# A change to a kernel

A Trainium2 kernel in raw Bass. Each change is traced through the code before it is run; then its result is given, and at the end why.

## The inputs

From the reference program:

~~~python
kernel_name = 'mk_xattn_ffn_d2_seqx_r4_d2b562'
~~~

The reference program's inputs, by name, type and shape:

~~~text
x: float32 [16, 128, 256]
ctx_1024: float32 [16, 128, 256]
L0_xattn_Wq: float32 [256, 256]
L0_xattn_Wk: float32 [256, 256]
L0_xattn_Wv: float32 [256, 256]
L0_xattn_Wo: float32 [256, 256]
L0_ffn_ln1_g: float32 [256]
L0_ffn_ln1_b: float32 [256]
L0_ffn_w1: float32 [1024, 256]
L0_ffn_b1: float32 [1024]
L0_ffn_ln2_g: float32 [1024]
L0_ffn_ln2_b: float32 [1024]
L0_ffn_w2: float32 [256, 1024]
L0_ffn_b2: float32 [256]
L1_xattn_ifgate_w: float32 [16, 768]
L1_xattn_ifgate_b: float32 [16]
L1_xattn_outnorm_w: float32 [256]
L1_ffn_weight: float32 [256, 256]
L1_ffn_gate_w: float32 [8, 256]
L1_ffn_lora_U: float32 [8, 16, 256]
L1_ffn_lora_V: float32 [8, 256, 16]
~~~

## The kernel

This version passes the check below. Parts that the changes do not touch are left out, as marked.

~~~python
from contextlib import ExitStack
import concourse.bass as bass
from concourse import mybir
F32 = mybir.dt.float32
BF16 = mybir.dt.bfloat16
ALU = mybir.AluOpType
ACT = mybir.ActivationFunctionType
AX_X = mybir.AxisListType.X
NB, S, D = 16, 128, 256
KC = D // 128
H0, DH0 = 16, 16
H1, DH1 = 8, 32
F = 1024
FC = F // 128
E, R = 8, 16
ER = E * R
NM = D + ER + E
EPS = 1e-5
MAGIC = 12582912.0
PARTS = 3
STACK = 6 * DH0
LOADED = 7 * 16
STORED = 2 * 16
GP = 2
NG = NB // GP
class Turn:
    def __init__(self, b, slot, used):
        self.b, self.slot, self.used = b, slot, used
def peeled(t, n, unroll, stages):
    return [Turn(b, b % unroll, b // unroll) if 0 <= b < n else None for b in range(t, t - stages, -1)]
def pipeline(eng, n, unroll, stages, turn, head=4, first=0, tail=True):
    for t in range(first, n + stages - 1 if tail else n):
        turn(*peeled(t, n, unroll, stages))
def done(eng, sem, at, count, per=1, extra=0):
    if isinstance(at.b, int) and per * (at.b + count) + extra <= 0:
        return
    eng.wait_ge(sem, (at.b + count) * per + extra)
class Chain:
    def __init__(self, eng, sem, per):
        self.eng, self.sem, self.per = eng, sem, per
    def start(self, at):
        self.base, self.n = at.b * self.per, 0
    def mark(self, ins):
        self.n += 1
        ins.then_inc(self.sem, 1)
        return self.base + self.n
    def link(self, ins):
        self.eng.wait_ge(self.sem, self.mark(ins))
    def end(self):
        assert self.n == self.per, (self.n, self.per)
def build(nc, A):
    ctx = ExitStack()
    with ctx:
        def sb(name, shape, dt=F32):
            return ctx.enter_context(nc.sbuf_tensor(name, shape, dt))
        def sem(name):
            return ctx.enter_context(nc.semaphore(name))
        scr_q = nc.dram_tensor("scr_q", [NG, PARTS, GP, 128, KC * S], BF16, kind="Internal").ap()
        scr_k = nc.dram_tensor("scr_k", [NG, PARTS, GP, 128, KC * S], BF16, kind="Internal").ap()
        X = sb("X", [128, NB, D])
        CTXT = sb("CTXT", [128, KC, NB * S])
        QT = sb("QT", [128, KC, NB * S])
        wqk = sb("wqk", [128, KC, 2 * D]); wvo = sb("wvo", [128, KC, 2 * D])
        wq, wk = wqk[:, :, 0:D], wqk[:, :, D:2 * D]
        wv, wo = wvo[:, :, 0:D], wvo[:, :, D:2 * D]
        w1f = sb("w1f", [128, KC, F]); w2f = sb("w2f", [128, FC, D])
        w1q = sb("w1q", [128, KC, F], BF16); w2q = sb("w2q", [128, FC, D], BF16)
        wg = sb("wg", [128, 2 * KC + KC, 2 * H1])
        wd = sb("wd", [128, KC, NM]); wlv = sb("wlv", [ER, D])
        rows = sb("rows", [128, 4 * D + 2 * H1 + 3 * F])
        ln1g, ln1b, b2r, gain = [rows[:, i * D:(i + 1) * D] for i in range(4)]
        ln2g, ln2b, b1r = [rows[:, 4 * D + i * F:4 * D + (i + 1) * F] for i in range(3)]
        gbias = rows[:, 4 * D + 3 * F:]
        identf = sb("identf", [128, 128]); identb = sb("identb", [128, 128], BF16)
        upper = sb("upper", [128, 128]); maskb = sb("maskb", [128, 128], BF16)
        onesf = sb("onesf", [128, 128]); mhalf = sb("mhalf", [128, H1])
        sel = sb("sel", [128, PARTS, NB, 4, H1], BF16)
        rowsel = sb("rowsel", [128, 4 * H1], BF16)
        wabs = sb("wabs", [128, 2]); wmean = sb("wmean", [128, 2])
        wscale = sb("wscale", [128, 2])
        spare = sb("spare", [128, 2])
        st = [sb(f"st{i}", [128, 12]) for i in range(2)]
        mv = [sb(f"mv{i}", [128, GP, 2]) for i in range(2)]
        ve = [sb(f"ve{i}", [128, GP]) for i in range(2)]
        rs = [sb(f"rs{i}", [128, GP]) for i in range(2)]
        lnb = [sb(f"lnb{i}", [128, GP, D]) for i in range(2)]
        lnT = [sb(f"lnT{i}", [128, KC, GP * S]) for i in range(2)]
        qpart = [sb(f"qpart{i}", [128, PARTS, GP, KC * S], BF16) for i in range(2)]
        kpart = [sb(f"kpart{i}", [128, PARTS, GP, KC * S], BF16) for i in range(2)]
        rest = [sb(f"rest{i}", [128, KC * GP * S]) for i in range(2)]
# ... lines 91 to 99 left out
        PS = ctx.enter_context(nc.psum_tensor("PS", [128, 8, 512], F32))
# ... lines 101 to 121 left out
        def chunks(w):
            return w.rearrange("(c p) n -> p c n", p=128)
# ... lines 124 to 144 left out
        PRET = w1f[:].rearrange("p c n -> p (c n)")[0:2 * H1, :]
# ... lines 146 to 164 left out
        APARTS = sb("APARTS", [128, 4, S], BF16); MPARTS = sb("MPARTS", [128, 4, S], BF16)
        Mt = sb("Mt", [128, 128]); EM = sb("EM", [128, NB, H1])
        g = sem("g_vector_chain"); g_tp = sem("g_gates_transposed"); g_pre = sem("g_pre_ready")
        g_th = sem("g_tanh_ready"); g_act = sem("g_scalar_steps"); g_pe = sem("g_sums_ready")
        g_e = sem("g_u_less_one_ready"); g_sel = sem("g_parts_placed"); g_AP = sem("g_a_parts_ready")
        g_a = sem("g_a_parts_chain"); g_m = sem("g_max_parts_chain")
        vx2 = [sb(f"vx2{i}", [128, H1, 64]) for i in range(2)]
        dT = [lnT[i][:].rearrange("p c t -> p (c t)") for i in range(2)]
        smT = [lnb[i][:].rearrange("p c t -> p (c t)") for i in range(2)]
        yTc = sb("yTc", [128, 512]); yc = [sb(f"yc{i}", [128, H1, DH1 + 1]) for i in range(2)]; den = sb("den", [128, H1, 4])
        hd = [sb(f"hd{i}", [128, D]) for i in range(2)]
        hv = [hd[i][:].rearrange("p (h e) -> p h e", h=H1) for i in range(2)]
        hsq = [sb(f"hsq{i}", [128, D]) for i in range(2)]
        ms = [sb(f"ms{i}", [128, H1]) for i in range(2)]; rr = [sb(f"rr{i}", [128, H1]) for i in range(2)]
        c_ld = [sem(f"c_loaded{i}") for i in range(2)]
        c_z = sem("c_zeroed")
        c_arg = sem("c_log_d_ready"); c_s = sem("c_scores_ready"); c_d = sem("c_d_ready")
        c_sm = sem("c_weights_ready"); c_pv = sem("c_pv_done"); c_yT = sem("c_yT_ready")
        c_t4 = sem("c_y_transposed"); c_ch = sem("c_norm_chain")
        c_ms = sem("c_meansq_ready"); c_sq = sem("c_squares_ready"); c_y = sem("c_y_ready"); c_yg = sem("c_gained_ready")
        c_rr = sem("c_rrms_ready"); c_x = sem("c_x_updated"); c_hd = sem("c_heads_ready")
        nd = sb("nd", [128, D]); xT = sb("xT", [128, KC, S])
        smd = [sb(f"smd{i}", [128, 16]) for i in range(2)]; ginv = sb("ginv", [128, 1])
        eD = sb("eD", [128, E])
        esum = sb("esum", [128, 1])
        gt = sb("gt", [128, ER]); gtT = sb("gtT", [ER, S]); ngm = sb("ngm", [128, 1])
        outb = [rest[i][:, 0:D] for i in range(2)]
        d_c1 = sem("d_ln_chain"); d_w = sem("d_variance_ready"); d_r = sem("d_rstd_ready"); d_p = sem("d_power_ready")
        d_n = sem("d_ln_ready"); d_t = sem("d_ln_transposed"); d_xT = sem("d_xT_ready")
        d_m = sem("d_products_done"); d_mx = sem("d_gate_max_ready"); d_e = sem("d_gate_exp_ready")
        d_c2 = sem("d_gate_chain"); d_g = sem("d_gated_ready"); d_gt = sem("d_gated_transposed")
        d_gT = sem("d_gatedT_ready"); d_l = sem("d_lora_done"); d_o = sem("d_out_ready")
        d_st = [sem(f"d_stored{i}") for i in range(2)]
        block = ctx.enter_context(nc.Block())
        @block.sync
        def _(sp):
            def load_group(g):
                if g >= 4:
                    sp.wait_ge(p_ln, g - 3)
                    sp.wait_ge(p_k, g - 3)
                rows_g, cols_g = slice(g * GP, (g + 1) * GP), slice(g * GP * S, (g + 1) * GP * S)
                sp.dma_start(X[:, rows_g, :], x_v[:, rows_g, :]).then_inc(p_x[g % 4], 16)
                sp.dma_start(CTXT[:, :, cols_g], ctxT_v[:, :, cols_g]).then_inc(p_x[g % 4], 16)
            def load_weights(part):
# ... lines 209 to 212 left out
                elif part == 2:
                    sp.dma_start(w2f[:], chunks(A["w2T"])).then_inc(s_w12[1], 16)
                else:
                    sp.dma_start(wg[:], chunks(A["wg"])).then_inc(s_w, 16)
                    sp.dma_start(wd[:], chunks(A["wd"])).then_inc(s_w, 16)
                    sp.dma_start(wlv[:], A["loraV"]).then_inc(s_w, 16)
            def store_parts(g):
                sp.wait_ge(p_low, g + 1)
                sp.wait_ge(p_parts, g + 1)
                for buf, scr in ((qpart, scr_q), (kpart, scr_k)):
                    sp.dma_start(scr[g].rearrange("n j p x -> p (n j) x"),
                                 buf[g % 2][:].rearrange("p n j x -> p (n j) x")).then_inc(p_stored[g % 2], 16)
            def load_stacks(at):
# ... lines 226 to 231 left out
                q, k = qst[at.slot], kst[at.slot]
                qd, kd = [scr[at.used * 2 + at.slot // 2, :, at.slot % 2].rearrange("n (i h) x -> i n (h x)", i=DH0)
                          for scr in (scr_q, scr_k)]
                for dst, src in ((q[0:48], qd[:, 0:1].to_broadcast([DH0, 3, H0 * S])), (k[0:48], kd),
# ... lines 236 to 251 left out
            def turn_a(f, _b, _c):
                if f and not (isinstance(f.b, int) and f.b < 4):
                    if not isinstance(f.b, int) and f.slot == 0:
                        for i in range(2):
                            sp.wait_ge(p_stored[i], NG // 2 * STORED)
                    load_stacks(f)
                if f and isinstance(f.b, int) and 2 <= f.b < 6:
                    load_weights(f.b - 2)
            pipeline(sp, NB, 4, 3, turn_a, head=8)
            sp.wait_ge(c_z, 1)
            def load_c(at):
                done(sp, c_pv, at, -1)
                sp.dma_start(vx2[at.slot % 2][:, :, 0:DH1],
                             A["ctx"][at.b].rearrange("t (h e) -> t h e", h=H1)).then_inc(c_ld[at.slot % 2], 16)
            def store_out(at):
                sp.wait_ge(d_o, at.b + 1)
                sp.dma_start(A["out"][at.b], outb[at.slot % 2]).then_inc(d_st[at.slot % 2], 16)
            def turn_cd(n, _a, _b, _c, _e, d):
                if n:
                    load_c(n)
                if d:
                    store_out(d)
            pipeline(sp, NB, 4, 6, turn_cd)
            for i in range(2):
                sp.wait_ge(d_st[i], 16 * NB // 2)
        @block.gpsimd
        def _(pool):
            n = [0]
            def step(ins):
                n[0] += 1
                ins.then_inc(s_cc, 1)
                pool.wait_ge(s_cc, n[0])
            gp = nc.gpsimd
            step(gp.memset(mhalf[:], -0.5))
            step(gp.memset(identf[:], 0.0))
            step(gp.affine_select(out=identf[:], in_=identf[:], compare_op=ALU.not_equal, fill=1.0, base=0,
                                  pattern=[[-1, 128]], channel_multiplier=1))
            gp.memset(junk[:, 0:2], 0.0).then_inc(s_const, 1)
            pool.wait_ge(s_const, 1)
            def turn_p(f, _ln, _b):
                if f:
                    pool.wait_ge(p_ve, f.b + 1)
                    done(pool, p_ln, f, -1)
                    gp.tensor_tensor(rs[f.slot % 2][:], ve[f.slot % 2][:], mhalf[:, 0:GP], ALU.pow).then_inc(p_rs, 1)
            pipeline(pool, NG, 4, 3, turn_p)
            pool.wait_ge(p_rs, NG)
            for i in range(2):
                step(gp.memset(vx[i][:, :, DH0:32], 0.0))
                step(gp.memset(vx[i][:, :, DH0:DH0 + 1], 1.0))
            step(gp.memset(onesf[:], 1.0))
            step(gp.tensor_copy(identb[:], identf[:]))
            gp.memset(junk[:, 0:2], 0.0).then_inc(s_const, 1)
            pool.wait_ge(s_const, 2)
            step(gp.affine_select(out=upper[:], in_=onesf[:], compare_op=ALU.is_ge, fill=0.0, base=0,
                                  pattern=[[1, 128]], channel_multiplier=-1))
            step(gp.memset(maskb[:], 0.0))
            step(gp.affine_select(out=maskb[:], in_=maskb[:], compare_op=ALU.is_ge, fill=-30000.0, base=0,
                                  pattern=[[1, 128]], channel_multiplier=-1))
            step(gp.memset(sel[:], 0.0))
            for k in range(PARTS):
                step(gp.tensor_copy(sel[:, k, :, k, :], identf[:].rearrange("p (b h) -> p b h", b=NB)))
            step(gp.memset(rowsel[:], 0.0))
            for k in range(4):
                v = rowsel[:].rearrange("p (b h) -> p b h", b=4)
                step(gp.affine_select(out=v, in_=v, compare_op=ALU.not_equal, fill=1.0, base=-8 * k,
                                      pattern=[[-32, 4], [-1, H1]], channel_multiplier=1))
            for i in range(2):
                step(gp.memset(vx2[i][:, :, DH1:64], 1.0))
            gp.memset(junk[:, 0:2], 0.0).then_inc(c_z, 1)
            tq = [0]
            def tlink(ins):
                tq[0] += 1
                ins.then_inc(s_tq, 1)
                pool.wait_ge(s_tq, tq[0])
            def ternary_step(step):
                i = step // 3
                w, q = [t[:].rearrange("p c n -> p (c n)") for t in ((w1f, w1q), (w2f, w2q))[i]]
                if step == 0:
                    pool.wait_ge(s_wq, 3)
                if step % 3 == 0:
                    tlink(gp.tensor_scalar(w, w, wscale[:, i:i + 1], MAGIC, ALU.mult, ALU.add))
                elif step % 3 == 1:
                    tlink(gp.tensor_scalar(w, w, MAGIC, -1.0, ALU.subtract, ALU.max))
                else:
                    gp.tensor_scalar(q, w, 1.0, None, ALU.min).then_inc(s_tern, 1)
            def scale_rows(i):
                row, by = ((b1r, wscale[:, 0:1]), (ln2g, wmean[:, 1:2]), (ln2b, wmean[:, 1:2]))[i]
                tlink(gp.tensor_scalar(row, row, by, None, ALU.mult))
            def turn_a(_f, _b, _c, d):
                if d:
                    z = sm1[d.slot % 2]
                    pool.wait_ge(l_w, d.b + 1)
                    gp.tensor_tensor(z[:, 3:4], z[:, 2:3], mhalf[:, 0:1], ALU.pow).then_inc(l_r, 1)
                    if 3 <= d.b < 9:
                        ternary_step(d.b - 3)
                    elif 9 <= d.b < 12:
                        scale_rows(d.b - 9)
                    pool.wait_ge(l_c, d.b * 7 + 3)
                    gp.tensor_tensor(X[:, d.b, :], X[:, d.b, :], b2r, ALU.add).then_inc(l_xb, 1)
            pool.wait_ge(s_rows, 16)
            pipeline(pool, NB, 4, 4, turn_a, tail=False)
            def turn_b(tau, _a, _b, p, q, _c, _d, e, _f, _g):
                if q:
                    pool.wait_ge(b_n2, q.b + 1)
                    gp.tensor_tensor(n2[q.slot], n2[q.slot], ln2g, ALU.mult).then_inc(b_g2, 1)
                if p or e:
                    now, was = tau % 2, (tau - 1) % 2
                    pool.wait_ge(b_ve, tau - 1)
                    if tau > 3:
                        pool.wait_ge(b_n2, min(NB, tau - 3))
                    if tau > 7:
                        pool.wait_ge(b_n3, tau - 7)
                    gp.tensor_tensor(rs23[now][:], ve23[was][:], mhalf[:, 0:2], ALU.pow).then_inc(b_rs, 1)
                    pool.wait_ge(b_rs, tau - 1)
                    gp.tensor_tensor(sh23[now][:], nm23[was][:], rs23[now][:], ALU.mult).then_inc(b_sh, 1)
                if q:
                    pool.wait_ge(b_g2, q.b + 1)
                    gp.tensor_tensor(n2[q.slot], n2[q.slot], ln2b, ALU.add).then_inc(b_h2, 1)
            turn_a(*peeled(NB, NB, 4, 4))
            turn_b(2, *peeled(2, NB, 4, 9))
            turn_a(*peeled(NB + 1, NB, 4, 4))
            turn_a(*peeled(NB + 2, NB, 4, 4))
            for tau in range(3, NB + 8):
                turn_b(tau, *peeled(tau, NB, 4, 9))
            def turn_cd(_n, _a, b, c, _e, _d):
                if b:
                    pool.wait_ge(c_y, b.b + 1)
                    done(pool, c_x, b, -1)
                    gp.tensor_tensor(hv[b.slot % 2], yc[b.slot % 2][:, :, 0:DH1],
                                     gain.rearrange("p (h e) -> p h e", h=H1), ALU.mult).then_inc(c_yg, 1)
                if c:
                    z = smd[c.slot % 2]
                    pool.wait_ge(d_w, c.b + 1)
                    done(pool, d_n, c, -1)
                    gp.tensor_tensor(z[:, 3:4], z[:, 2:3], mhalf[:, 0:1], ALU.pow).then_inc(d_p, 1)
                    pool.wait_ge(d_p, c.b + 1)
                    gp.tensor_tensor(z[:, 5:6], z[:, 4:5], z[:, 3:4], ALU.mult).then_inc(d_r, 1)
                if b:
                    pool.wait_ge(c_ms, b.b + 1)
                    gp.tensor_tensor(rr[b.slot % 2][:], ms[b.slot % 2][:], mhalf[:], ALU.pow).then_inc(c_rr, 1)
            pipeline(pool, NB, 4, 6, turn_cd)
        @block.vector
        def _(dve):
            v = nc.vector
            def take_wait(i=0):
                v.memset(spare[:, i:i + 1], 0.0)
            c1 = Chain(dve, p_st, 2)
            def turn_p(f, a, b, c):
                def parts(at, n):
                    bank, buf = ((4, kpart), (2, qpart))[n]
                    return (PS[:, bank + at.slot % 2, :].rearrange("p (c j t) -> p j c t", c=KC, j=GP),
                            [buf[at.slot % 2][:, i].rearrange("p j (c t) -> p j c t", c=KC) for i in range(PARTS)],
                            rest[n][:].rearrange("p (j c t) -> p j c t", j=GP, c=KC))
                def part_low(n):
                    _product, flat, r4 = parts(c, n)
                    dve.wait_ge(p_mid, c.b * 2 + n + 1)
                    return v.tensor_tensor(flat[2], r4, flat[1], ALU.subtract)
                def part_rest(n):
                    product, flat, r4 = parts(b, n)
                    dve.wait_ge(p_hi, b.b * 2 + n + 1)
                    v.tensor_tensor(r4, product, flat[0], ALU.subtract).then_inc(p_rest, 1)
# ... lines 413 to 422 left out
                if f:
                    dve.wait_ge(p_x[f.slot], 32 * (f.used + 1))
                    c1.start(f)
                    v.bn_stats(st[f.slot % 2][:, 0:6], X[:, f.b * GP, :])
# ... lines 427 to 442 left out
            def wlink(ins):
                k[0] += 1
                ins.then_inc(s_wq, 1)
                dve.wait_ge(s_wq, k[0])
            def weight_means():
                dve.wait_ge(s_wtot, 1)
                wlink(v.tensor_scalar(wmean[:], PS[:, 7, 0:2], 1.0 / (D * F), 1e-5, ALU.mult, ALU.max))
                wlink(v.reciprocal(wscale[:], wmean[:]))
                wlink(v.tensor_scalar(least[:], wmean[:, 1:2], 1e-5, None, ALU.mult))
            def sum_weights():
                dve.wait_ge(s_rows, 16)
                dve.wait_ge(s_w, 16 * 3)
                wlink(v.tensor_scalar(gain, gain, 1.0, None, ALU.add))
                wlink(v.tensor_scalar(wlv[:], wlv[:], 1.0 / R, None, ALU.mult))
                wlink(v.tensor_tensor(wg[:, KC:2 * KC, :], wg[:, KC:2 * KC, :], wg[:, 2 * KC:3 * KC, :], ALU.add))
            cl = Chain(dve, l_c, 7)
            def take_max(f, hg):
                dve.wait_ge(a_s1, f.b * 4 + hg + 1)
                if hg == 0:
                    done(dve, a_s2, f, -1, 4)
                v.tensor_reduce(negm[f.slot % 2][:, 4 * hg:4 * hg + 4], PS[:, 2 + hg % 2, :].rearrange("p (h k) -> p h k", h=4),
                                AX_X, ALU.max, negate=True).then_inc(a_mx, 1)
            def normalise(c):
                y4 = PS[:, 6, :].rearrange("p (h e) -> p h e", h=H0)
# ... lines 467 to 470 left out
                v.tensor_tensor(yb[:].rearrange("p (h e) -> p h e", h=H0), y4[:, :, 0:DH0],
                                rl[:].unsqueeze(2).to_broadcast([128, H0, DH0]), ALU.mult).then_inc(a_y, 1)
            def update(c):
                dve.wait_ge(a_o, c.b + 1)
                v.tensor_tensor(X[:, c.b, :], PS[:, 7, 256:512], X[:, c.b, :], ALU.add).then_inc(a_x, 1)
            def ln1_stats(d):
                cl.start(d)
                z = sm1[d.slot % 2]
                dve.wait_ge(a_x, d.b + 1)
                done(dve, l_u, d, -1)
                take_wait()
                return cl.mark(v.bn_stats(z[:, 8:14], X[:, d.b, :]))
# ... lines 483 to 510 left out
            def turn_a(f, _b, c, d):
                if c:
                    normalise(c)
                    if c.b == 3:
                        weight_means()
                    if c.b == 9:
                        sum_weights()
                if f:
                    take_max(f, 0)
                    take_max(f, 1)
                if d:
                    bn = ln1_stats(d)
                if f:
                    take_max(f, 2)
                if d:
                    centred = ln1_centre(d, bn)
                if f:
                    take_max(f, 3)
                if d:
                    ln1_scale(d, centred)
                if c and c.b == NB - 2:
                    hidden(Turn(0, 0, 0))
                if c:
                    update(c)
# ... lines 535 to 557 left out
            def spreads(b, d, tau):
# ... lines 559 to 565 left out
                v.tensor_scalar(nm23[tau % 2][:], mv23[tau % 2][:, :, 0], -1.0, None, ALU.mult).then_inc(b_ve, 1)
            def turn_b(tau, _a, b, _p, _q, c, d, _e, _f, g):
                if c:
                    q3.start(c)
                    zc = sm3[c.slot % 2]
                    dve.wait_ge(b_h2, c.b + 1)
                    top = q3.mark(v.tensor_reduce(zc[:, 0:1], n2[c.slot], AX_X, ALU.max, apply_absolute_value=True))
                if g:
                    dve.wait_ge(b_pre, g.b + 1)
                    v.tensor_copy(PRET[:, g.b * S:(g.b + 1) * S], PS[0:2 * H1, 1, 0:S]).then_inc(b_PRE, 1)
                if c:
                    dve.wait_ge(b_c3, top)
                    unit = q3.mark(v.tensor_scalar(zc[:, 1:2], zc[:, 0:1], least[:], 1.0 / 127.0, ALU.max, ALU.mult))
                    dve.wait_ge(b_c3, unit)
                    v.reciprocal(zc[:, 3:4], zc[:, 1:2]).then_inc(b_s3, 1)
                    q3.end()
                if b:
                    hidden(b)
                if d:
                    q4.start(d)
                    zd = sm4[d.slot % 2]
                    dve.wait_ge(b_m2, d.b + 1)
                    dve.wait_ge(l_xb, d.b + 1)
                    v.scalar_tensor_tensor(out=X[:, d.b, :], in0=PS[:, 0, 0:256], scalar=sm3[d.slot % 2][:, 1:2], in1=X[:, d.b, :],
                                           op0=ALU.mult, op1=ALU.add).then_inc(b_x, 1)
                    dve.wait_ge(b_x, d.b + 1)
                    take_wait(1)
                    bn = q4.mark(v.bn_stats(zd[:, 0:6], X[:, d.b, :]))
                    dve.wait_ge(b_c4, bn)
                    take_wait(1)
                    q4.mark(v.bn_aggr(mv23[tau % 2][:, 1, :], zd[:, 0:6]))
                    q4.end()
                if b:
                    stats2(b, tau)
                if b or d:
                    spreads(b, d, tau)
# ... lines 602 to 619 left out
            def link(ins):
                gn[0] += 1
                ins.then_inc(g, 1)
                dve.wait_ge(g, gn[0])
            dve.wait_ge(g_tp, 1)
            v.tensor_tensor(preg[:], PS[:, 0, 0:256].rearrange("p (b n) -> p b n", b=NB),
                            gbias.unsqueeze(1).to_broadcast([128, NB, 2 * H1]), ALU.add).then_inc(g_pre, 1)
            dve.wait_ge(g_th, 1)
            v.tensor_scalar(Ig[:], th[:, :, 0:H1], 15.0, None, ALU.mult)
# ... lines 629 to 657 left out
            v.tensor_tensor(pm[:, 2, :], rm, pm[:, 1, :], ALU.subtract).then_inc(g_m, 1)
            dve.wait_ge(g_tp, 2)
            link(v.tensor_copy(Mt[:], PS[:, 1, 128:256]))
            v.tensor_tensor(Mt[:], Mt[:], PS[:, 1, 256:384], ALU.subtract).then_inc(g_pre, 1)
            dve.wait_ge(g_sel, 2)
            v.tensor_copy(MPARTS[:], PS[:, 5, :].rearrange("p (g s) -> p g s", g=4)).then_inc(g_pre, 1)
            SC1 = float(DH1) ** -0.5
            k1 = Chain(dve, d_c1, 2)
            k2 = Chain(dve, d_c2, 1)
            cc = Chain(dve, c_ch, 5)
            def turn_cd(_n, a, b, c, _e, d):
                def weights(n):
                    if n == 0:
                        dve.wait_ge(c_s, a.b + 1)
                        done(dve, c_pv, a, 0)
                    dve.wait_ge(c_d, a.b * 2 + n + 1)
                    v.scalar_tensor_tensor(out=smT[n].rearrange("p (j t) -> p j t", j=4),
                                           in0=PS[:, 2:6, n * 128:(n + 1) * 128], scalar=SC1,
                                           in1=dT[n].rearrange("p (j t) -> p j t", j=4),
                                           op0=ALU.mult, op1=ALU.mult).then_inc(c_sm, 1)
                if d:
                    k2.start(d)
                    dve.wait_ge(d_m, d.b + 1)
                    v.tensor_reduce(ngm[:], PS[:, 7, D + ER:NM], AX_X, ALU.max, negate=True).then_inc(d_mx, 1)
                    dve.wait_ge(d_e, d.b + 1)
                    d_inv = k2.mark(v.reciprocal(ginv[:], esum[:]))
                    done(dve, d_gt, d, 0)
                    dve.wait_ge(d_c2, d_inv)
                    v.scalar_tensor_tensor(out=gt[:].rearrange("p (e r) -> p e r", e=E),
                                           in0=PS[:, 7, D:D + ER].rearrange("p (e r) -> p e r", e=E),
                                           scalar=ginv[:], in1=eD[:].unsqueeze(2).to_broadcast([128, E, R]),
                                           op0=ALU.mult, op1=ALU.mult).then_inc(d_g, 1)
                    k2.end()
                if a:
                    weights(0)
                    weights(1)
                if c:
                    dve.wait_ge(c_yg, c.b + 1)
                    dve.wait_ge(c_rr, c.b + 1)
                    v.tensor_tensor(hv[c.slot % 2], hv[c.slot % 2],
                                    rr[c.slot % 2][:].unsqueeze(2).to_broadcast([128, H1, DH1]), ALU.mult).then_inc(c_hd, 1)
                if d:
                    dve.wait_ge(d_l, d.b + 1)
                    if d.b >= 2:
                        dve.wait_ge(d_st[d.slot % 2], d.b // 2 * 16)
# ... lines 703 to 748 left out
        def _(act):
            s = nc.scalar
            def turn_p(_st, f, b):
                def high(n, ready, bank, buf):
                    act.wait_ge(ready, b.b + 1)
                    flat = [buf[b.slot % 2][:, i].rearrange("p j (c t) -> p j c t", c=KC) for i in range(2)]
                    s.activation(flat[0], PS[:, bank + b.slot % 2, :].rearrange("p (c j t) -> p j c t", c=KC, j=GP),
                                 ACT.Copy).then_inc(p_hi, 1)
                    return flat[1]
                def middle(n, mid):
                    act.wait_ge(p_rest, b.b * 2 + n + 1)
                    s.activation(mid, rest[n][:].rearrange("p (j c t) -> p j c t", j=GP, c=KC), ACT.Copy).then_inc(p_mid, 1)
                if b:
                    if not (isinstance(b.b, int) and b.b < 2):
                        act.wait_ge(p_stored[b.slot % 2], (b.used * 2 + b.slot // 2) * STORED)
                    mid_k = high(0, p_k, 4, kpart)
                if f:
                    act.wait_ge(p_tr, f.b + 1)
                    done(act, p_q, f, -1)
                    s.activation(lnT[f.slot % 2][:].rearrange("p c t -> p (c t)"), PS[:, f.slot % 2, :], ACT.Copy).then_inc(p_lnT, 1)
                if b:
                    mid_q = high(1, p_q, 2, qpart)
# ... lines 771 to 773 left out
            def weight_sum(i):
                act.wait_ge(s_w12[i], 16)
                w, q = ((w1f, w1q), (w2f, w2q))[i]
                s.activation(q[:].rearrange("p c n -> p (c n)"), w[:].rearrange("p c n -> p (c n)"), ACT.Abs,
                             accum_out=wabs[:, i:i + 1]).then_inc(s_wsum, 1)
            act.wait_ge(s_const, 2)
            def columns(a):
                act.wait_ge(b_t1, a.b + 1)
                done(act, b_m1, a, 0)
                s.activation(hT[:].rearrange("p c t -> p (c t)"), PS[:, 4, 0:256], ACT.Copy, bias=-MAGIC).then_inc(b_hT, 1)
            def level(e):
                act.wait_ge(l_c, e.b * 7 + 7)
                s.activation(u1[e.b], u1[e.b], ACT.Copy, scale=sm1[e.slot % 2][:, 6:7], bias=MAGIC).then_inc(l_u, 1)
            def turn_a(f, b, c, _d, e):
                def exp(hg):
                    act.wait_ge(a_s2, b.b * 4 + hg + 1)
                    done(act, a_pv, b, -1, 4, hg + 1)
                    s.activation(pT[:, hg, :], PS[:, hg % 2, :], ACT.Exp, scale=float(DH0) ** -0.5).then_inc(a_e, 1)
                if b:
                    exp(0)
                    exp(1)
                    if b.b == NB - 1:
                        columns(Turn(0, 0, 0))
                    exp(2)
                if c:
                    act.wait_ge(a_t2, c.b + 1)
                    done(act, a_o, c, 0)
                    s.activation(yT2[:].rearrange("p c t -> p (c t)"), PS[:, 7, 0:256], ACT.Copy).then_inc(a_yT2, 1)
                if b:
                    exp(3)
                    act.wait_ge(a_pv, b.b * 4 + 4)
                    done(act, a_t4, b, 0)
                    s.activation(yT[:], PS[:, 5, :], ACT.Copy).then_inc(a_yT, 1)
                if f:
                    act.wait_ge(a_vm, f.b + 1)
                    done(act, a_pv, f, -1, 4)
                    s.activation(vx[f.slot % 2][:, :, 0:DH0], PS[:, 4, 0:256].rearrange("p (h e) -> p h e", h=H0),
                                 ACT.Copy).then_inc(a_v, 1)
                    if isinstance(f.b, int) and f.b in (3, 4):
                        weight_sum(f.b - 3)
                if e:
                    level(e)
            pipeline(act, NB, 4, 5, turn_a, tail=False)
            def gelu(b):
                act.wait_ge(b_hb, b.b + 1)
                done(act, b_n2, b, -1)
                s.activation(gl[b.slot], hb[b.slot], ACT.Gelu, scale=wmean[:, 0:1]).then_inc(b_gl, 1)
            def turn_b(tau, a, b, p, _q, c, d, e, f, _g):
                if d:
                    act.wait_ge(b_t8, d.b + 1)
                    done(act, b_m2, d, 0)
                    s.activation(h2T[:].rearrange("p c t -> p (c t)"), PS[:, 5:7, :].rearrange("p a n -> p (a n)"),
                                 ACT.Copy, bias=-MAGIC).then_inc(b_h2T, 1)
                if a:
                    columns(a)
                if c:
                    if c.b == 0:
                        act.wait_ge(s_tern, 2)
                    act.wait_ge(b_s3, c.b + 1)
                    done(act, b_t8, c, 0)
                    s.activation(u2, n2[c.slot], ACT.Copy, scale=sm3[c.slot % 2][:, 3:4], bias=MAGIC).then_inc(b_u2, 1)
                if f:
                    act.wait_ge(b_t3, f.b + 1)
                    s.activation(QT[:, :, f.b * S:(f.b + 1) * S], PS[:, 7, 0:256].rearrange("p (c t) -> p c t", c=KC),
                                 ACT.Copy).then_inc(b_QT, 1)
                if b:
                    gelu(b)
                if p:
                    act.wait_ge(b_sh, tau - 1)
                    done(act, b_u2, p, -1)
                    s.activation(n2[p.slot], gl[p.slot], ACT.Identity, scale=rs23[tau % 2][:, 0:1],
                                 bias=sh23[tau % 2][:, 0:1]).then_inc(b_n2, 1)
                if e:
                    act.wait_ge(b_sh, tau - 1)
                    done(act, b_t3, e, 0)
                    s.activation(n3[:], X[:, e.b, :], ACT.Identity, scale=rs23[tau % 2][:, 1:2],
                                 bias=sh23[tau % 2][:, 1:2]).then_inc(b_n3, 1)
# ... lines 851 to 866 left out
            act.wait_ge(g_sel, 1)
            s.activation(APARTS[:], PS[:, 4, :].rearrange("p (g s) -> p g s", g=4), ACT.Copy).then_inc(g_AP, 1)
            act.wait_ge(g_pre, 3)
            s.activation(EM[:].rearrange("p b h -> p (b h)"), Mt[:], ACT.Exp, scale=-1.0).then_inc(g_act, 1)
            def turn_cd(n, a, b, c, e, d):
                def exp(half):
                    act.wait_ge(c_arg, n.b * 2 + half + 1)
                    done(act, c_sm, n, -1, 2, half + 1)
                    s.activation(dT[half], PS[:, half, :], ACT.Exp).then_inc(c_d, 1)
                if d:
                    act.wait_ge(d_mx, d.b + 1)
                    done(act, d_g, d, 0)
                    s.activation(eD[:], PS[:, 7, D + ER:NM], ACT.Exp, bias=ngm[:], accum_out=esum[:]).then_inc(d_e, 1)
                if b:
                    act.wait_ge(c_t4, b.b + 1)
                    done(act, c_yg, b, -1)
                    done(act, c_ms, b, -1)
                    s.activation(yc[b.slot % 2][:], PS[:, 0, :].rearrange("p (h e) -> p h e", h=H1)[:, :, 0:DH1 + 1],
                                 ACT.Copy).then_inc(c_y, 1)
                    act.wait_ge(c_y, b.b + 1)
                    s.activation(hsq[b.slot % 2][:].rearrange("p (h e) -> p h e", h=H1), yc[b.slot % 2][:, :, 0:DH1],
                                 ACT.Square).then_inc(c_sq, 1)
                if e:
                    act.wait_ge(d_t, e.b + 1)
                    done(act, d_m, e, 0)
                    s.activation(xT[:].rearrange("p c t -> p (c t)"), PS[:, 1, 0:256], ACT.Copy).then_inc(d_xT, 1)
                if d:
                    act.wait_ge(d_gt, d.b + 1)
                    done(act, d_l, d, 0)
                    s.activation(gtT[:], PS[:, 6, 0:128], ACT.Copy).then_inc(d_gT, 1)
                if n:
                    exp(0)
                if a:
                    act.wait_ge(c_pv, a.b + 1)
                    done(act, c_t4, a, 0)
                    s.activation(yTc[:], PS[:, 6, :], ACT.Copy).then_inc(c_yT, 1)
                if n:
                    exp(1)
                if c:
                    act.wait_ge(d_r, c.b + 1)
                    done(act, d_t, c, 0)
                    s.activation(nd[:], X[:, c.b, :], ACT.Identity, scale=smd[c.slot % 2][:, 3:4],
                                 bias=smd[c.slot % 2][:, 5:6]).then_inc(d_n, 1)
            pipeline(act, NB, 4, 6, turn_cd)
        @block.tensor
        def _(pe):
# ... lines 913 to 915 left out
            def turn_p(_st, f, b):
                def project(w, rhs, bank, s_out):
                    for oc in range(KC):
                        for kc in range(KC):
                            last = t.matmul(PS[:, bank + b.slot % 2, oc * 256:(oc + 1) * 256],
                                            w[:, kc, oc * 128:(oc + 1) * 128], rhs(kc), start=(kc == 0), stop=(kc == KC - 1))
                    last.then_inc(s_out, 1)
                if b:
                    pe.wait_ge(p_x[b.slot], 32 * (b.used + 1))
                    done(pe, p_rest, b, -1, 2)
                    project(wk, lambda kc: CTXT[:, kc, bass.ds(b.b * GP * S, GP * S)], 4, p_k)
                if f:
                    pe.wait_ge(p_ln, f.b + 1)
                    done(pe, p_lnT, f, -1)
                    for i in range(GP):
                        for c in range(KC):
                            last = t.transpose(PS[:, f.slot % 2, c * 256 + i * S:c * 256 + (i + 1) * S],
                                               lnb[f.slot % 2][:, i, c * 128:(c + 1) * 128], identf[:])
                    last.then_inc(p_tr, 1)
                if b:
# ... lines 936 to 960 left out
            def turn_a(f, b, c):
# ... lines 962 to 971 left out
                def for_max(hg):
                    done(pe, a_mx, f, 0, 4, hg - 1)
                    for j in range(4):
                        h = 4 * hg + j
                        last = t.matmul(PS[:, 2 + hg % 2, j * 128:(j + 1) * 128], qst[f.slot][0:STACK, h, :],
                                        kst[f.slot][0:STACK, h, :], start=True, stop=True)
                    last.then_inc(a_s1, 1)
# ... lines 979 to 996 left out
                if f:
                    pe.wait_ge(a_ld[f.slot], LOADED * (f.used + 1))
                    for_max(0)
                    for_max(1)
# ... lines 1001 to 1010 left out
                if c:
                    pe.wait_ge(a_y, c.b + 1)
                    done(pe, a_x, c, 0)
                    if isinstance(c.b, int) and c.b == 3:
                        pe.wait_ge(s_wsum, 2)
                        t.matmul(PS[:, 7, 0:2], onesf[:], wabs[:], start=True, stop=True).then_inc(s_wtot, 1)
                        pe.wait_ge(s_wq, 1)
                    for i in range(KC):
# ... lines 1019 to 1042 left out
            pipeline(pe, NB, 4, 3, turn_a, head=8, tail=False)
            def turn_b(a, _b, _p, _q, c, d, _e, f, _g):
                if a:
                    columns(a)
                if f:
                    if f.b == 0:
                        pe.wait_ge(a_x, NB)
                    pe.wait_ge(b_n3, f.b + 1)
                    done(pe, b_QT, f, 0)
                    for i in range(KC):
                        last = t.transpose(PS[:, 7, i * 128:(i + 1) * 128], n3[:, i * 128:(i + 1) * 128], identf[:])
                    last.then_inc(b_t3, 1)
                if d:
                    if d.b == 0:
                        pe.wait_ge(s_tern, 2)
                        pe.wait_ge(a_e, 4 * NB)
                    pe.wait_ge(b_h2T, d.b + 1)
                    done(pe, b_x, d, 0)
                    for i in range(FC):
                        last = t.matmul(PS[:, 0, 0:256], h2T[:, i, :], w2q[:, i, :], start=(i == 0), stop=(i == FC - 1))
                    last.then_inc(b_m2, 1)
                if c:
                    if c.b == 0:
                        pe.wait_ge(a_yT, NB)
                        pe.wait_ge(a_y, NB)
                    pe.wait_ge(b_u2, c.b + 1)
                    done(pe, b_h2T, c, 0)
                    for i in range(FC):
                        last = t.transpose(PS[:, 5 + i // 4, (i % 4) * 128:(i % 4 + 1) * 128],
                                           u2[:, i * 128:(i + 1) * 128], identf[:])
                    last.then_inc(b_t8, 1)
                if f:
                    if f.b == 0:
                        pe.wait_ge(s_wq, 6)
                    pe.wait_ge(b_QT, f.b + 1)
                    done(pe, b_PRE, f, 0)
                    for i in range(2 * KC):
                        src = QT if i < KC else CTXT
                        last = t.matmul(PS[0:2 * H1, 1, 0:S], wg[:, i, :], src[:, i % KC, f.b * S:(f.b + 1) * S],
                                        start=(i == 0), stop=(i == 2 * KC - 1))
                    last.then_inc(b_pre, 1)
                if a:
                    up(a)
# ... lines 1086 to 1091 left out
            for b in range(NB):
                last = t.transpose(PS[:, 0, b * 16:(b + 1) * 16], PRET[:, b * S:(b + 1) * S], identf[0:16, 0:16])
            last.then_inc(g_tp, 1)
            If = Ig[:].rearrange("p b h -> p (b h)"); spf = spg[:].rearrange("p b h -> p (b h)")
            pe.wait_ge(g_pre, 2)
            t.matmul(PS[:, 1, 0:128], If, identf[:], start=True, stop=False)
            t.matmul(PS[:, 1, 0:128], spf, upper[:], start=False, stop=True)
            t.matmul(PS[:, 1, 256:384], upper[:], spf, start=True, stop=True).then_inc(g_pe, 1)
            pe.wait_ge(g, 6)
            t.transpose(PS[:, 1, 128:256], MT[:], identf[:]).then_inc(g_tp, 1)
            for n, parts_ready, steps in ((0, g_a, 4), (1, g_m, 5)):
                pe.wait_ge(parts_ready, steps)
# ... lines 1104 to 1106 left out
                                        sel[:, k, 4 * q:4 * q + 4].rearrange("p b s h -> p (b s h)"), part[n][:, k, :],
                                        start=(k == 0), stop=(k == PARTS - 1))
                last.then_inc(g_sel, 1)
            def turn_cd(n, a, b, _c, e, d):
                def log_d(half):
                    if n.b == 0 and half == 0:
                        pe.wait_ge(g_AP, 1)
                        pe.wait_ge(g_pre, 4)
                    done(pe, c_d, n, -1, 2, half + 1)
                    if half == 0:
                        done(pe, c_y, n, -1)
                    else:
                        done(pe, d_xT, n, -3)
                    hs = n.slot * H1 + 4 * half
                    bank = PS[:, half, :]
                    t.matmul(bank, identb[:], maskb[:].unsqueeze(1).to_broadcast([128, 4, 128]), start=True, stop=False)
                    for j in range(4):
                        t.matmul(bank[:, j * 128:(j + 1) * 128], rowsel[:, hs + j:hs + j + 1].to_broadcast([128, 128]),
                                 MPARTS[:, n.used, :], start=False, stop=False, skip_group_check=True)
                    t.matmul(bank, APARTS[:, n.used, :], rowsel[:, hs:hs + 4].unsqueeze(2).to_broadcast([128, 4, 128]),
                             start=False, stop=True).then_inc(c_arg, 1)
                def exps_read(half):
                    pe.wait_ge(c_d, a.b * 2 + half + 1 if a else 2 * NB)
                if b:
                    pe.wait_ge(c_yT, b.b + 1)
                    exps_read(0)
                    for i in range(4):
                        last = t.transpose(PS[:, 0, i * 128:(i + 1) * 128], yTc[:, i * 128:(i + 1) * 128], identf[:])
                    last.then_inc(c_t4, 1)
                if a:
                    done(pe, c_sm, a, 0, 2)
                    for c in range(KC):
                        for j in range(4):
                            rows32 = slice(32 * j, 32 * j + 32)
                            last = t.matmul(PS[:, 2 + j, c * 128:(c + 1) * 128], CTXT[rows32, c, a.b * S:(a.b + 1) * S],
                                            QT[rows32, c, a.b * S:(a.b + 1) * S], start=True, stop=True)
                    last.then_inc(c_s, 1)
                if e:
                    pe.wait_ge(d_n, e.b + 1)
                    exps_read(1)
                    for i in range(KC):
                        last = t.transpose(PS[:, 1, i * 128:(i + 1) * 128], nd[:, i * 128:(i + 1) * 128], identf[:])
                    last.then_inc(d_t, 1)
                if d:
                    pe.wait_ge(d_g, d.b + 1)
                    pe.wait_ge(c_yT, b.b + 1 if b else NB)
                    t.transpose(PS[:, 6, 0:128], gt[:], identf[:]).then_inc(d_gt, 1)
                if n:
                    log_d(0)
                if d:
                    pe.wait_ge(d_gT, d.b + 1)
                    t.matmul(PS[:, 7, 0:D], gtT[:], wlv[:], start=False, stop=True, skip_group_check=True).then_inc(d_l, 1)
                if a:
                    pe.wait_ge(c_ld[a.slot % 2], 16 * (a.b // 2 + 1))
                    pe.wait_ge(c_sm, a.b * 2 + 2)
                    for h in range(H1):
                        last = t.matmul(PS[64 * (h % 2):64 * (h % 2) + 64, 6, (h // 2) * 128:(h // 2 + 1) * 128],
                                        vx2[a.slot % 2][:, h, :], smT[h // 4][:, (h % 4) * 128:(h % 4 + 1) * 128],
                                        start=True, stop=True)
                    last.then_inc(c_pv, 1)
                if n:
                    log_d(1)
                if e:
                    pe.wait_ge(d_xT, e.b + 1)
                    done(pe, d_o, e, 0)
                    for kc in range(KC):
                        last = t.matmul(PS[:, 7, 0:NM], xT[:, kc, :], wd[:, kc, :], start=(kc == 0), stop=(kc == KC - 1))
                    last.then_inc(d_m, 1)
            pipeline(pe, NB, 4, 6, turn_cd)
def kernel(**inputs):
    import numpy as np
    import concourse.bacc as bacc
    from concourse.bass_utils import run_bass_kernel_spmd as run
    a = {k: np.asarray(v) for k, v in inputs.items()}
    def t2(w):
        return np.ascontiguousarray(w.T)
    def by_dim(w):
        return w.reshape(D, 2, 8, DH0).transpose(0, 1, 3, 2).reshape(D, D)
# ... lines 1185 to 1196 left out
    }
    nc = bacc.Bacc("TRN2", target_bir_lowering=False, num_devices=1)
    arrays = {k: np.ascontiguousarray(v) for k, v in arrays.items()}
    aps = {k: nc.dram_tensor("in_" + k, v.shape, mybir.dt.from_np(v.dtype), kind="ExternalInput").ap() for k, v in arrays.items()}
    aps["out"] = nc.dram_tensor("out", [NB, S, D], F32, kind="ExternalOutput").ap()
# ... lines 1202 to 1204 left out
~~~

## The check

Each version is built for the chip and then run in the instruction-level simulator with its race detector on. The run must end, and the outputs must be finite and agree with the reference within bounds. A version can fail by a data race, a semaphore race, a deadlock, NaN or inf, wrong values, a read of memory that it has not written, or a refusal by the build. The simulator fills memory that was never written with NaN and refuses most reads of bytes that still belong to an earlier tile. The race detector takes semaphore waits and drains, with what follows from them, as order. Queue order serves between TensorE's matmuls and transposes, except in the row-tile case below; on another engine it does not order a compute instruction's write after an earlier compute instruction's read, whatever the distance. It also counts as data races, when nothing orders them, two engines on one PSUM bank and 32-partition quadrant, reads included; two matmuls from different row tiles of one tiling mode into one bank and quadrant; and two Pool instructions in which different Q7 cores both read or both write the same 16 partitions, the cores being counted from each operand's start partition. A wait on an engine's compute instruction covers its earlier compute instructions. Most reads of SBUF or PSUM bytes last written under another tensor's name are refused, padding included.

## Change 1, to the kernel above

~~~diff
--- before.py
+++ after.py
@@ -72,7 +72,7 @@
         ln2g, ln2b, b1r = [rows[:, 4 * D + i * F:4 * D + (i + 1) * F] for i in range(3)]
         gbias = rows[:, 4 * D + 3 * F:]
         identf = sb("identf", [128, 128]); identb = sb("identb", [128, 128], BF16)
-        upper = sb("upper", [128, 128]); maskb = sb("maskb", [128, 128], BF16)
+        upper = sb("upper", [128, 128])
         onesf = sb("onesf", [128, 128]); mhalf = sb("mhalf", [128, H1])
         sel = sb("sel", [128, PARTS, NB, 4, H1], BF16)
         rowsel = sb("rowsel", [128, 4 * H1], BF16)
@@ -178,7 +178,7 @@
         ms = [sb(f"ms{i}", [128, H1]) for i in range(2)]; rr = [sb(f"rr{i}", [128, H1]) for i in range(2)]
         c_ld = [sem(f"c_loaded{i}") for i in range(2)]
         c_z = sem("c_zeroed")
-        c_arg = sem("c_log_d_ready"); c_s = sem("c_scores_ready"); c_d = sem("c_d_ready")
+        c_arg = sem("c_log_d_ready"); c_s = sem("c_scores_ready"); c_d = sem("c_d_ready"); c_k = sem("c_d_masked")
         c_sm = sem("c_weights_ready"); c_pv = sem("c_pv_done"); c_yT = sem("c_yT_ready")
         c_t4 = sem("c_y_transposed"); c_ch = sem("c_norm_chain")
         c_ms = sem("c_meansq_ready"); c_sq = sem("c_squares_ready"); c_y = sem("c_y_ready"); c_yg = sem("c_gained_ready")
@@ -304,9 +304,6 @@
             pool.wait_ge(s_const, 2)
             step(gp.affine_select(out=upper[:], in_=onesf[:], compare_op=ALU.is_ge, fill=0.0, base=0,
                                   pattern=[[1, 128]], channel_multiplier=-1))
-            step(gp.memset(maskb[:], 0.0))
-            step(gp.affine_select(out=maskb[:], in_=maskb[:], compare_op=ALU.is_ge, fill=-30000.0, base=0,
-                                  pattern=[[1, 128]], channel_multiplier=-1))
             step(gp.memset(sel[:], 0.0))
             for k in range(PARTS):
                 step(gp.tensor_copy(sel[:, k, :, k, :], identf[:].rearrange("p (b h) -> p b h", b=NB)))
@@ -373,12 +370,19 @@
             turn_a(*peeled(NB + 2, NB, 4, 4))
             for tau in range(3, NB + 8):
                 turn_b(tau, *peeled(tau, NB, 4, 9))
-            def turn_cd(_n, _a, b, c, _e, _d):
+            def turn_cd(n, _a, b, c, _e, _d):
+                def masked(half):
+                    pool.wait_ge(c_d, n.b * 2 + half + 1)
+                    d3 = dT[half].rearrange("p (j t) -> p j t", j=4)
+                    gp.affine_select(out=d3, in_=d3, compare_op=ALU.is_ge, fill=0.0, base=0,
+                                     pattern=[[0, 4], [1, 128]], channel_multiplier=-1).then_inc(c_k, 1)
                 if b:
                     pool.wait_ge(c_y, b.b + 1)
                     done(pool, c_x, b, -1)
                     gp.tensor_tensor(hv[b.slot % 2], yc[b.slot % 2][:, :, 0:DH1],
                                      gain.rearrange("p (h e) -> p h e", h=H1), ALU.mult).then_inc(c_yg, 1)
+                if n:
+                    masked(0)
                 if c:
                     z = smd[c.slot % 2]
                     pool.wait_ge(d_w, c.b + 1)
@@ -386,6 +390,8 @@
                     gp.tensor_tensor(z[:, 3:4], z[:, 2:3], mhalf[:, 0:1], ALU.pow).then_inc(d_p, 1)
                     pool.wait_ge(d_p, c.b + 1)
                     gp.tensor_tensor(z[:, 5:6], z[:, 4:5], z[:, 3:4], ALU.mult).then_inc(d_r, 1)
+                if n:
+                    masked(1)
                 if b:
                     pool.wait_ge(c_ms, b.b + 1)
                     gp.tensor_tensor(rr[b.slot % 2][:], ms[b.slot % 2][:], mhalf[:], ALU.pow).then_inc(c_rr, 1)
@@ -670,7 +676,7 @@
                     if n == 0:
                         dve.wait_ge(c_s, a.b + 1)
                         done(dve, c_pv, a, 0)
-                    dve.wait_ge(c_d, a.b * 2 + n + 1)
+                    dve.wait_ge(c_k, a.b * 2 + n + 1)
                     v.scalar_tensor_tensor(out=smT[n].rearrange("p (j t) -> p j t", j=4),
                                            in0=PS[:, 2:6, n * 128:(n + 1) * 128], scalar=SC1,
                                            in1=dT[n].rearrange("p (j t) -> p j t", j=4),
@@ -893,7 +899,7 @@
                 if d:
                     act.wait_ge(d_gt, d.b + 1)
                     done(act, d_l, d, 0)
-                    s.activation(gtT[:], PS[:, 6, 0:128], ACT.Copy).then_inc(d_gT, 1)
+                    s.activation(gtT[:], PS[:, 1, 256:384], ACT.Copy).then_inc(d_gT, 1)
                 if n:
                     exp(0)
                 if a:
@@ -1119,20 +1125,14 @@
                         done(pe, d_xT, n, -3)
                     hs = n.slot * H1 + 4 * half
                     bank = PS[:, half, :]
-                    t.matmul(bank, identb[:], maskb[:].unsqueeze(1).to_broadcast([128, 4, 128]), start=True, stop=False)
+                    t.matmul(bank, APARTS[:, n.used, :], rowsel[:, hs:hs + 4].unsqueeze(2).to_broadcast([128, 4, 128]),
+                             start=True, stop=False)
                     for j in range(4):
-                        t.matmul(bank[:, j * 128:(j + 1) * 128], rowsel[:, hs + j:hs + j + 1].to_broadcast([128, 128]),
-                                 MPARTS[:, n.used, :], start=False, stop=False, skip_group_check=True)
-                    t.matmul(bank, APARTS[:, n.used, :], rowsel[:, hs:hs + 4].unsqueeze(2).to_broadcast([128, 4, 128]),
-                             start=False, stop=True).then_inc(c_arg, 1)
+                        last = t.matmul(bank[:, j * 128:(j + 1) * 128], rowsel[:, hs + j:hs + j + 1].to_broadcast([128, 128]),
+                                        MPARTS[:, n.used, :], start=False, stop=(j == 3))
+                    last.then_inc(c_arg, 1)
                 def exps_read(half):
                     pe.wait_ge(c_d, a.b * 2 + half + 1 if a else 2 * NB)
-                if b:
-                    pe.wait_ge(c_yT, b.b + 1)
-                    exps_read(0)
-                    for i in range(4):
-                        last = t.transpose(PS[:, 0, i * 128:(i + 1) * 128], yTc[:, i * 128:(i + 1) * 128], identf[:])
-                    last.then_inc(c_t4, 1)
                 if a:
                     done(pe, c_sm, a, 0, 2)
                     for c in range(KC):
@@ -1141,29 +1141,36 @@
                             last = t.matmul(PS[:, 2 + j, c * 128:(c + 1) * 128], CTXT[rows32, c, a.b * S:(a.b + 1) * S],
                                             QT[rows32, c, a.b * S:(a.b + 1) * S], start=True, stop=True)
                     last.then_inc(c_s, 1)
+                if b:
+                    pe.wait_ge(c_yT, b.b + 1)
+                    exps_read(0)
+                    for i in range(4):
+                        last = t.transpose(PS[:, 0, i * 128:(i + 1) * 128], yTc[:, i * 128:(i + 1) * 128], identf[:])
+                    last.then_inc(c_t4, 1)
                 if e:
                     pe.wait_ge(d_n, e.b + 1)
                     exps_read(1)
                     for i in range(KC):
                         last = t.transpose(PS[:, 1, i * 128:(i + 1) * 128], nd[:, i * 128:(i + 1) * 128], identf[:])
                     last.then_inc(d_t, 1)
-                if d:
-                    pe.wait_ge(d_g, d.b + 1)
-                    pe.wait_ge(c_yT, b.b + 1 if b else NB)
-                    t.transpose(PS[:, 6, 0:128], gt[:], identf[:]).then_inc(d_gt, 1)
                 if n:
                     log_d(0)
                 if d:
-                    pe.wait_ge(d_gT, d.b + 1)
-                    t.matmul(PS[:, 7, 0:D], gtT[:], wlv[:], start=False, stop=True, skip_group_check=True).then_inc(d_l, 1)
+                    pe.wait_ge(d_g, d.b + 1)
+                    exps_read(1)
+                    t.transpose(PS[:, 1, 256:384], gt[:], identf[:]).then_inc(d_gt, 1)
                 if a:
                     pe.wait_ge(c_ld[a.slot % 2], 16 * (a.b // 2 + 1))
                     pe.wait_ge(c_sm, a.b * 2 + 2)
+                    pe.wait_ge(c_yT, a.b)
                     for h in range(H1):
                         last = t.matmul(PS[64 * (h % 2):64 * (h % 2) + 64, 6, (h // 2) * 128:(h // 2 + 1) * 128],
                                         vx2[a.slot % 2][:, h, :], smT[h // 4][:, (h % 4) * 128:(h % 4 + 1) * 128],
                                         start=True, stop=True)
                     last.then_inc(c_pv, 1)
+                if d:
+                    pe.wait_ge(d_gT, d.b + 1)
+                    t.matmul(PS[:, 7, 0:D], gtT[:], wlv[:], start=False, stop=True, skip_group_check=True).then_inc(d_l, 1)
                 if n:
                     log_d(1)
                 if e:
~~~

### Trace

1. The diff, in its order.
 - `maskb` goes from the allocations; semaphore `c_k` is added; the two Pool steps that filled `maskb` go.
 - Pool `turn_cd` gains `masked(0)` and `masked(1)`: wait `c_d`, in-place `affine_select` on `dT[half]`, increment `c_k`.
 - DVE `weights(n)` waits `c_k` instead of `c_d`.
 - ACT copies `gtT` from bank 1, columns 256:384, instead of bank 6.
 - PE `log_d`: no mask matmul; the APARTS matmul starts the bank, four MPARTS matmuls follow, the last increments `c_arg`.
 - PE order: scores (a) before y transposes (b); the `gt` transpose (d) goes to bank 1, after `log_d(0)`; PV gains a wait on `c_yT`; the LoRA matmul follows PV.

2. Mask removal. Does anything printed still read `maskb`? Its only printed use was the removed matmul. The removed `step` calls each wait on a running local count, so no constant of `s_cc` shifts in the printed lines. `identb` is still written. This closes.

3. Pool mask. Are the operands legal and the predicate right? `dT` is a view of `lnT` in SBUF, fp32, so Pool may touch it. The pattern `[[0, 4], [1, 128]]` with multiplier -1 keeps t - p >= 0, the removed mask's predicate, repeated for four heads. The bank has the source position on partitions, since APARTS is stationary with 128 columns, and t in the free dimension. The fill replaces the value, so a finite masked result agrees with exp(-30000) = 0. Whether an unmasked exponent passes the fp32 range depends on gate inputs that are not printed; nothing can be concluded about inf.

4. Count of `c_k`. Head n gives 2n+1 and 2n+2 in Pool program order; `weights` waits `a.b * 2 + n + 1`: 1 and 2 for batch 0, 15 and 16 for batch 7, 31 and 32 for batch 15. Only Pool increments it. Is `dT` reused too early? ACT `exp` waits `c_sm` of batch n-1, half included; `c_sm` follows the DVE read, which follows `c_k`. RAW from ACT to Pool is `c_d`. Closed.

5. Can Pool's new waits lock? In turn t, `masked(0)` needs exp(0), which needs `log_d(0)` and stands on ACT after the `gtT` copy of that turn. That copy needs `d_gt`, hence `d_g`, from DVE's first block of the turn. `masked(1)` needs `log_d(1)`, behind PV, which needs `c_sm` of batch a, so masks of turn t-1. In that turn Pool also waits `d_w`, for batch c; its increment lies in left-out DVE lines. On DVE, `weights` precede the `d_l` wait, so PV before LoRA creates no cycle. No cycle is visible in the printed lines.

6. `log_d` accumulation. APARTS writes all 512 columns with start, clearing the bank's bits, then setting them; each MPARTS matmul adds to its 128 columns. The sum is the same as before without the mask. By the Trainium skill, stop has no effect on hardware. The Trainium skill does not say how the check treats the dropped `skip_group_check`; that stays open and carries no verdict.

7. PV and bank 6. In `turn_cd`, bank 6 is now written by PV only. With `a` = 1 the new wait is `c_yT` >= 1, that is, batch 0's `yTc` copy read bank 6; with `a` = 0 it is 0. At `a` = 15 it is 15. Closed. Scores moved ahead of y transposes use banks 2 to 5 under `done(pe, c_sm, a, 0, 2)`, which covers the DVE reads of the previous batch. Closed.

8. Bank 7 with the later LoRA. It waits `d_gT`, which follows `d_gt` and so `d_g`; that covers ACT's `eD` read and DVE's `gt` read. The next products wait `d_o`. Closed.

9. Bank 1, the new home of the `gt` transpose. The users in one turn are: PE `nd` transposes (e) at 0:256, ACT `xT` copy reading 0:256, PE `gt` transpose (d) at 256:384, ACT `gtT` copy, then `log_d(1)` and exp(1). `log_d(1)` follows PE's wait on `d_gT`, and ACT's `gtT` copy stands after its `xT` copy, so that side closes.

10. Is the `xT` copy finished before the `gt` transpose writes bank 1? Take t = 5: n=5, a=4, b=3, c=2, e=1, d=0. PE transposes `nd` of batch 1 and increments `d_t` to 2. `log_d(0)` waits `c_d` >= 9 and `c_y` >= 4. Then come `pe.wait_ge(d_g, d.b + 1)` = 1 and `exps_read(1)`, `c_d` >= 10, an exponential of turn 4. ACT in turn 5 does `eD` (`d_e` 1), `yc` (`c_y` 4), Square, then `xT` after `d_t` >= 2. So `c_y` 4 is an ACT instruction before `xT`.

11. Could `d_g` = 1 carry the order? DVE issues it first in its turn, after `d_e` 1, which ACT increments before `yc`, Square and `xT`. The older DVE work belongs to turn 4 and cannot depend on `xT` of batch 1, whose `d_t` comes only in PE turn 5. The wait that would name it, `done(pe, d_xT, n, -3)` = `d_xT` >= 2, sits in `log_d(1)`, after the `gt` transpose; `pe.wait_ge(d_xT, e.b + 1)` is later still.

12. The columns are disjoint, 0:256 against 256:384, but both cover all 128 partitions of bank 1. The Trainium skill states that a TensorE write and a ScalarE read on one bank and quadrant collide even at disjoint columns. In turns 5 to 15, and likewise the drain turns with both e and d (to t = 19), nothing orders the pair. Before the change `gt` used bank 6, so this conflict is new.

13. Weighing. Values, counts and the other banks hold in the printed lines. The fault is the `gt` transpose into bank 1 against ACT's `xT` read, unordered on every schedule from turn 5. Open points, the dropped group flag and the range of the unmasked exponent, rest on unseen facts and rank below it. The forecast is a PSUM bank conflict reported as a data race.

Verdict before the run: it fails with a data race (chance of passing: 5 in 100).

### Result

The version failed with a data race.

~~~text
PsumBankConflict: PSUM bank conflict (core 0): PE WRITE(PS) and the earlier Activation READ(PS) both use PSUM bank 1, partitions 0-31, and nothing orders them: the earlier instruction is Activation instruction #314 and engine PE is only synchronized with Activation instructions through #312.
Prior Instruction I-3774 : ACT Activation wait:S[d_products_done]>=1 out=[dt.float32@xT_set:[[256, 128], [1, 256]]] in=[dt.float32@PS_set+512:[[4096, 128], [1, 256]], 0, 1, 0] func=ActivationFunctionType.Copy  update:S[d_xT_ready]++1
Current Instruction I-6731 :  PE Matmult wait:S[c_d_ready]>=10 out=[dt.float32@PS_set+768:[[4096, 128], [1, 128]]] in=[dt.float32@identf_set:[[128, 128], [1, 128]], dt.float32@gt_set:[[128, 128], [1, 128]]] start_tensor_calc=True stop_tensor_calc=True is_transpose=True tile_size=(128, 128) tile_position=(0, 0)  update:S[d_gated_transposed]++1
~~~

## Trying a fix

Steps 10 to 12 found this. The message's `S[d_products_done]>=1` makes I-3774 the `xT` copy of batch 1; I-6731, at `S[c_d_ready]>=10`, is the `gt` transpose of turn 5. Activation #312 is the `c_y` copy, two instructions before #314. A `d_xT` wait must precede that transpose.

~~~diff
--- before.py
+++ after.py
@@ -1159,4 +1159,5 @@
                     pe.wait_ge(d_g, d.b + 1)
                     exps_read(1)
+                    pe.wait_ge(d_xT, e.b + 1 if e else NB)
                     t.transpose(PS[:, 1, 256:384], gt[:], identf[:]).then_inc(d_gt, 1)
                 if a:
~~~

The wait names the `xT` copy: 2 in turn 5, 16 in turns 19 and 20. Its `d_t` is raised earlier in the same PE turn and its `d_m` in the turn before, so no cycle shows. `log_d(1)` still follows `d_gT`. No semaphore count changes. The remaining risk is a later fault hidden so far, in the unmasked exponents or in left-out lines; it weighs little. Chance of passing: 88 in 100.

The patched version passed the check.

The run confirms that the `d_xT` wait closes the conflict, without a deadlock and with values within bounds; the patched version was not run on a chip. It cures the fault and keeps the whole change. It gives up the overlap of ACT's `xT` copy with the `gt` transpose and PV. The 16 in turn 20 adds nothing: PE already waited for it in turn 19. The printed lines show no second place to mend.

## Why change 1 failed

The deciding rule is on the Trainium skill's page "PSUM — Partial Sum Buffer": two engines that access one PSUM bank and 32-partition quadrant at the same time collide, even at disjoint columns; the check reports such a pair when nothing orders it. Before the change the transpose wrote bank 6, behind `pe.wait_ge(c_yT, b.b + 1 if b else NB)`, which covers ACT's read of that bank. By that page, accesses that overlap on a chip raise `PSUM_COLLISION`, status 1004, with wrong read data.

The trace in hindsight. The forecast before the run of the change was right. Steps 10 to 12 decided it, and their numbers recount: `c_y` 4, `c_d` 10, `d_xT` 2, with e and d both present from turn 5 to turn 19.

In the simulator, the run of the patched version settles the open doubts: the dropped `skip_group_check` passes, the outputs stay finite with the unmasked exponent on the test's inputs, and neither `masked` nor the later LoRA matmul locks. Step 5 rested in part on left-out DVE lines for `d_w`. The patched version keeps those lines and adds only the `d_xT` wait, and the check reports no second fault.

To carry over. When a PE output moves to another PSUM bank, list every other engine's access to the same quadrants of that bank, in the same turn and in the turns around it. Find for each an order, direct or through other waits: before the write, a wait that covers the access, or before the access, a wait that covers the write. Disjoint columns do not help.
